# A change to a kernel

A Trainium2 kernel in Tile for eight cores. Each change is traced through the code before it is run; then its result is given, and at the end why.

## The inputs

From the reference program:

~~~python
kernel_name = 'mk_rec_standalone_d1_rec_eca47e'
def setup_float32(seed: int = 0):
    np.random.seed(seed)
    _w = jnp.asarray
    def _rec_inputs():
        import jax
        import jax.numpy as jnp
        _rk = jax.random.key(0)
        r_x = -0.000520686 + 1.00062 * jax.random.normal(jax.random.fold_in(_rk, 1), (4096, 32, 16), jnp.float32)
        return r_x
    r_x = _rec_inputs()
    def _L0_rec_setup():
        import jax, jax.numpy as jnp
        import numpy as np
        EPS = 1e-05
        ROWS, FIELDS, EMB = (4096, 32, 16)
        def _batchnorm(h, gamma, beta):
            mean = jnp.mean(h, axis=(0, 2), keepdims=True)
            var = jnp.var(h, axis=(0, 2), keepdims=True)
            return (h - mean) * jax.lax.rsqrt(var + EPS) * gamma[None, :, None] + beta[None, :, None]
        def _cin_layer(out, x, W, b, gamma, beta):
            r, _, e = x.shape
            h = jnp.einsum('rne,rfe->rnfe', out, x).reshape(r, -1, e)
            h = jnp.einsum('rce,oc->roe', h, W) + b[None, :, None]
            return _batchnorm(h, gamma, beta)
        key = jax.random.key(0)
        k = jax.random.split(key, 5)
        x = jax.random.normal(k[0], (ROWS, FIELDS, EMB), dtype=jnp.float32)
        W1 = jax.random.normal(k[1], (128, 1024), dtype=jnp.float32) * (1.0 / np.sqrt(1024))
        b1 = jax.random.normal(k[2], (128,), dtype=jnp.float32) * 0.01
        W2 = jax.random.normal(k[3], (128, 2048), dtype=jnp.float32) * (1.0 / np.sqrt(2048))
        b2 = jax.random.normal(k[4], (128,), dtype=jnp.float32) * 0.01
        g1 = jnp.ones((128,), jnp.float32)
        beta1 = jnp.zeros((128,), jnp.float32)
        g2 = jnp.ones((128,), jnp.float32)
        beta2 = jnp.zeros((128,), jnp.float32)
        return {'x': x, 'W1': W1, 'b1': b1, 'g1': g1, 'beta1': beta1, 'W2': W2, 'b2': b2, 'g2': g2, 'beta2': beta2}
    _L0_rec_all = _L0_rec_setup()
    _L0_rec_in = {k: v for k, v in _L0_rec_all.items() if k in ('W1', 'b1', 'g1', 'beta1', 'W2', 'b2', 'g2', 'beta2', )}
    del _L0_rec_all
    return {
        "r_x": r_x,
        "L0_rec_W1": _L0_rec_in["W1"],
        "L0_rec_b1": _L0_rec_in["b1"],
        "L0_rec_g1": _L0_rec_in["g1"],
        "L0_rec_beta1": _L0_rec_in["beta1"],
        "L0_rec_W2": _L0_rec_in["W2"],
        "L0_rec_b2": _L0_rec_in["b2"],
        "L0_rec_g2": _L0_rec_in["g2"],
        "L0_rec_beta2": _L0_rec_in["beta2"],
    }
def setup_inputs():
    return {k: jnp.asarray(v).astype(jnp.bfloat16) for k, v in setup_float32(0).items()}
~~~

## The kernel

This version passes the check below. Lines that stand in the diff are not repeated here, as marked.

~~~python
from concourse import mybir
import concourse.bass as bass
MARKS = (0, 1, 2, 3, 8, 12, 16)
GROUPS = [(0, 1, 3), (0, 4, 3), (1, 4, 3), (2, 4, 3), (4, 5, 1), (3, 4, 3)]
POOL_GROUP = 5
ALL = [list(range(8))]
EPS = 1e-5
NTOK = 65536.0
def input_shard_spec():
    return {"r_x": (("core_a", "core_b", "hbm"), None, None)}
def kernel(tc, ins, outs):
    nc = tc.nc
    bf, f32 = mybir.dt.bfloat16, mybir.dt.float32
    A = mybir.ActivationFunctionType
    O = mybir.AluOpType
    X = mybir.AxisListType.X
    E = mybir.EngineType
    x, out = ins["r_x"], outs[0]
    diffs = set([0])
    for i, j, n in GROUPS:
        for k in range(n):
            d = (MARKS[j + k] - MARKS[i]) % 32
            diffs.add(min(d, 32 - d))
    assert diffs == set(range(17))
    with (
        tc.sbuf_pool(name="cst", bufs=1) as cp,
        tc.sbuf_pool(name="wrk", bufs=1) as wp,
        tc.tile_pool(name="dr", bufs=1, space=bass.MemoryType.DRAM) as dp,
        tc.psum_pool(name="ps", bufs=1) as pp,
        tc.manual_schedule(engines={E.PE, E.DVE, E.Activation, E.Pool, E.SP}),
    ):
        early = tc.sbuf_pool(name="early", bufs=1)
        ep = early.__enter__()
        cnt = [0]
        def psum(shape, dtype, bank):
            cnt[0] += 1
            return pp.tile(shape, dtype, name=f"ps{cnt[0]}", offset=2048 * bank)
        def p1_tile():
            return ep.tile([128, 3, 512], bf, name="p1", tag="p1", bufs=7)
        def psq_tile():
            return ep.tile([128, 1, 512], bf, name="psq", tag="psq", bufs=2)
        spare = {"p1": [p1_tile()], "psq": [psq_tile()]}
        wz = ep.tile([128, 512], bf, name="wz")
        nc.vector.memset(wz[:], 0.0)
        def keep_warm(n, bank):
            pz = psum([128, 512], f32, bank)
            for _ in range(n):
                nc.tensor.matmul(pz[:], lhsT=wz[:, 0:128], rhs=wz[:], start=True, stop=True)
        xs = ep.tile([128, 4, 32, 16], bf, name="xs")
        xv = x.rearrange("(p a) f e -> p a (f e)", a=4)
        w1 = ep.tile([128, 1024], bf, name="w1")
        w2 = ep.tile([128, 2048], bf, name="w2")
        nc.sync.dma_start(out=xs[:, 0].rearrange("p f e -> p (f e)"), in_=xv[:, 0])
        nc.scalar.dma_start(out=w1[:], in_=ins["L0_rec_W1"][:, :])
        nc.scalar.dma_start(out=w2[:], in_=ins["L0_rec_W2"][:, :])
        nc.sync.dma_start(out=xs[:, 1:4].rearrange("p a f e -> p a (f e)"), in_=xv[:, 1:4])
        warm = cp.tile([128, 1], f32, name="warm")
        nc.vector.memset(warm[:], 1.0)
        nc.scalar.activation(out=warm[:], in_=warm[:], func=A.Sqrt)
        ident = cp.tile([128, 128], bf, name="ident")
        nc.gpsimd.memset(ident[:], 1.0)
        nc.gpsimd.affine_select(out=ident[:], in_=ident[:], compare_op=O.is_equal, fill=0.0, base=0,
                                pattern=[[-1, 128]], channel_multiplier=1)
        perm = ep.tile([128, 6, 4, 32], bf, name="perm")
        idq = ident[:].rearrange("p (q f) -> p q f", q=4)
        for n_, m in enumerate(MARKS[1:]):
            nc.vector.tensor_copy(out=perm[:, n_, :, 0 : 32 - m], in_=idq[:, :, m:32])
            nc.vector.tensor_copy(out=perm[:, n_, :, 32 - m : 32], in_=idq[:, :, 0:m])
# ... lines 69 to 74 stand in the diff
            nc.gpsimd.affine_select(out=e16[:], in_=e16[:], compare_op=O.not_equal, fill=1.0, base=-16 * i,
                                    pattern=[[-1, 16], [0, 8]], channel_multiplier=1)
        mask4 = cp.tile([64, 4], f32, name="mask4")
        nc.gpsimd.memset(mask4[:], 1.0)
        nc.gpsimd.affine_select(out=mask4[:], in_=mask4[:], compare_op=O.is_ge, fill=0.0, base=0,
                                pattern=[[-16, 4]], channel_multiplier=1)
        nc.gpsimd.affine_select(out=mask4[:], in_=mask4[:], compare_op=O.is_ge, fill=0.0, base=15,
                                pattern=[[16, 4]], channel_multiplier=-1)
        m1 = cp.tile([8, 128], bf, name="m1")
        nc.gpsimd.memset(m1[:], 1.0)
        nc.gpsimd.affine_select(out=m1[:], in_=m1[:], compare_op=O.is_equal, fill=0.0, base=0,
                                pattern=[[0, 16], [1, 8]], channel_multiplier=-1)
        m2 = cp.tile([8, 4, 4, 4, 8], bf, name="m2")
        m2f = m2[:].rearrange("b j q g h -> b (j q g h)")
        nc.gpsimd.memset(m2[:], 0.0)
        for j in range(4):
            nc.gpsimd.memset(m2[:, j, :, j, :], -1.0 / NTOK)
        nc.gpsimd.affine_select(out=m2f, in_=m2f, compare_op=O.is_equal, fill=0.0, base=0,
                                pattern=[[0, 64], [1, 8]], channel_multiplier=-1)
        we = ep.tile([128, 48, 48], bf, name="we")
        w1v = w1[:].rearrange("o (u v) -> o u v", u=32)
        def wdiag(u0, v0):
            return bass.AP(we.tensor, 48 * u0 + v0, [list(we.ap[0]), [49, 32]])
        wslot, pairs = {}, [None] * 17
        n0 = 1
        for g, (i, j, n) in enumerate(GROUPS):
            for k in range(n):
                half = (MARKS[j + k] - MARKS[i]) % 32 == 16
                wslot[g, k] = 16 if half else n0
                pairs[wslot[g, k]] = (MARKS[i], MARKS[j + k])
                n0 += not half
# ... lines 106 to 112 stand in the diff
                    nc.tensor.transpose(dst[32 * q : 32 * q + 32, 128 * k : 128 * k + 128], xs[:, a, :, 4 * k + q], ident[:])
        def rotmm(a, n, bank):
            t = psum([128, 512], f32, bank)
            nc.tensor.matmul(t[:], lhsT=perm[:, n].rearrange("p q f -> p (q f)"), rhs=xt[:, a], start=True, stop=True)
            return rt[a][:, n], t[:]
        psq0 = ep.tile([128, 1, 512], bf, name="psq0")
        keep_warm(5, 5)
        px = [psum([128, 1024], bf, b) for b in (7, 6)]
        xpose(px[0][:, 0:512], 0)
        nc.vector.tensor_copy(out=xt[:, 0], in_=px[0][:, 0:512])
        rots = [rotmm(0, n, n) for n in range(3)]
        xpose(px[1][:, 0:512], 1)
        rots.append(rotmm(0, 3, 3))
        nc.scalar.copy(out=rots[0][0], in_=rots[0][1])
        nc.scalar.copy(out=rots[1][0], in_=rots[1][1])
        rots.append(rotmm(0, 4, 0))
        nc.scalar.copy(out=rots[2][0], in_=rots[2][1])
        rots.append(rotmm(0, 5, 1))
        nc.vector.tensor_copy(out=we[:, 0:32, 0:32], in_=w1v)
        nc.vector.tensor_copy(out=we[:, 0:32, 32:48], in_=we[:, 0:32, 0:16])
        nc.vector.tensor_copy(out=we[:, 32:48], in_=we[:, 0:16])
        nc.vector.tensor_copy(out=xt[:, 1], in_=px[1][:, 0:512])
        xpose(px[1][:, 512:1024], 2)
        nc.vector.tensor_copy(out=xt[:, 2], in_=px[1][:, 512:1024])
        nc.scalar.copy(out=rots[3][0], in_=rots[3][1])
        nc.scalar.copy(out=rots[4][0], in_=rots[4][1])
        xd1 = [None] + [dp.tile([4, 64, 512], bf, name=f"xd1_{a}") for a in range(1, 4)]
        xd2 = [dp.tile([32, 4, 512], bf, name=f"xd2_{a}") for a in range(4)]
        def spread(a):
            for h in range(2):
                nc.sync.dma_start(out=xd1[a][:, 32 * h : 32 * h + 32], in_=xt[:, a])
        def rotate(a):
            nc.sync.dma_start(out=rt[a][:, 0:3], in_=bass.AP(xd1[a].tensor, 512, [[64 * 512, 4], [512, 32], [1, 1536]]))
# ... lines 146 to 152 stand in the diff
            spread(3)
            rotate(2)
            rotate(3)
        spread(1)
        spread(2)
        rotate(1)
        write2(0)
        def xsrc(a, j):
            s = xd2[a][8 * j : 8 * j + 8]
            return s.rearrange("f q t -> f (q t)").unsqueeze(0).to_broadcast([16, 8, 2048])
        for b in range(4):
            pw = psum([128, 4, 128], f32, (4, 5, 6, 4)[b])
            for d in range(4 * b, 4 * b + 4):
                u, v = pairs[d]
                for n_, w_ in enumerate([(u, v), (v, u)] if d else [(0, 0)]):
                    for q in range(4):
                        nc.tensor.matmul(pw[32 * q : 32 * q + 32, d % 4], lhsT=wdiag(*w_), rhs=ident[:],
                                         start=n_ == 0, stop=n_ == (d > 0))
            nc.scalar.copy(out=w1t[:, 4 * b : 4 * b + 4], in_=pw[:])
            if b == 0:
                pw = psum([128, 128], bf, 2)
                for q in range(4):
# ... lines 175 to 185 stand in the diff
        for l in range(2):
            nc.gpsimd.tensor_scalar(out=bn[:, l : l + 1], in0=gb[:, 2 * l + 1 : 2 * l + 2], scalar1=NTOK, scalar2=None, op0=O.mult)
        b16 = cp.tile([128, 2], f32, name="b16")
        for l in range(2):
            nc.gpsimd.tensor_scalar(out=b16[:, l : l + 1], in0=gb[:, 2 * l + 1 : 2 * l + 2], scalar1=16.0, scalar2=None, op0=O.mult)
        bm = cp.tile([64, 4], f32, name="bm")
# ... lines 192 to 204 stand in the diff
        def sq(a):
            p = spare["psq"].pop() if spare["psq"] else psq_tile()
            nc.scalar.activation(out=p[:, 0], in_=src(a, 0, 1)[:, 0], func=A.Square)
            return p
        def prod(a, g):
            i, j, n = GROUPS[g]
            eng = nc.gpsimd if g == POOL_GROUP else nc.vector
            p = spare["p1"].pop() if spare["p1"] else p1_tile()
            in0 = src(a, i, 1)
# ... lines 214 to 232 stand in the diff
                f(a, n)
# ... lines 234 to 268 stand in the diff
        rcv1 = lp.tile([128, 8, 256], bf, name="rcv1")
        rA = lp.tile([128, 8, 384], bf, name="rA")
        rB = lp.tile([128, 8, 128], bf, name="rB")
        ot = lp.tile([128, 8, 4, 192], bf, name="ot")
# ... lines 273 to 292 stand in the diff
                nc.tensor.transpose(pw2[:, i, j], w2p[:, i, j], ident[:])
        psel = psum([128, 512], f32, 2)
# ... lines 295 to 355 stand in the diff
        w2n = cp.tile([128, 4, 4, 128], bf, name="w2n")
        for i in range(4):
            nc.vector.tensor_scalar(out=w2s[:, i], in0=w2t[:, i], scalar1=pe_[:, i : i + 1], scalar2=None, op0=O.mult)
# ... lines 359 to 373 stand in the diff
            for q in range(4):
                s = slice(32 * q, 32 * q + 32)
                nc.tensor.matmul(accq[q], lhsT=vt[s, :], rhs=xt[s, a, :], start=start, stop=stop)
        def chunk(accq, a, c, q, start, stop):
            nc.tensor.matmul(accq[q], lhsT=w2s[:, c // 4, c % 4, :],
# ... lines 379 to 416 stand in the diff
            else:
# ... lines 418 to 425 stand in the diff
                    for q in range(4):
                        chunk(accq, a, c, q, False, c == 15)
                evac2(acc, a)
                for c in range(16):
                    if c == 6:
# ... lines 431 to 441 stand in the diff
                    if u == 2:
                        unit_linear((4, 5))
                    if u != 1:
                        for c in range(16):
                            for v in (0, 1) if u == 0 else (u,):
                                lo, n = units[v]
# ... lines 448 to 455 stand in the diff
                    d = z[:, lo : lo + n]
                    while w > 128:
                        w //= 2
                        e = t[:, 512 - w : 512]
                        nc.vector.tensor_tensor(out=e, in0=d[:, 0:w], in1=d[:, w : 2 * w], op=O.add)
                        d = e
                    if u == 0:
# ... lines 463 to 471 stand in the diff
                ha = min(hi, 3)
                nc.vector.tensor_scalar(out=rA[:, r, 128 * lo : 128 * ha], in0=rA[:, r, 128 * lo : 128 * ha],
# ... lines 474 to 480 stand in the diff
                nc.scalar.copy(out=ot[:, r, lo:hi, 64:192], in_=pt[:, lo:hi])
                nc.sync.dma_start(out=ov[:, r, 192 * lo : 192 * hi], in_=ot[:, r, lo:hi].rearrange("p a c -> p (a c)"))
        late.__exit__(None, None, None)
~~~

## The check

Each version is built for the chip and then run in the instruction-level simulator with its race detector on. The run must end, and the outputs must be finite and agree with the reference within bounds. A version can fail by a data race, a semaphore race, a deadlock, NaN or inf, wrong values, a read of memory that it has not written, or a refusal by the build. The simulator fills memory that was never written with NaN and refuses most reads of bytes that still belong to an earlier tile. Tile gives a tile its slot at its first write; tiles of one tag take their slots in the order in which the code first writes them, while other ready work may be reordered; a deadlock over slots is found when the kernel is built.

## Change 1, to the kernel above

~~~diff
--- before.py
+++ after.py
@@ -69,6 +69,10 @@
         gb_raw = cp.tile([128, 4], bf, name="gb_raw")
         for k, nm in enumerate(("g1", "beta1", "g2", "beta2")):
             nc.sync.dma_start(out=gb_raw[:, k : k + 1], in_=ins["L0_rec_" + nm][:].unsqueeze(1))
+        gd_raw = cp.tile([128, 2], bf, name="gd_raw")
+        for h in range(2):
+            for k, nm in enumerate(("g1", "beta1")):
+                nc.sync.dma_start(out=gd_raw[64 * h : 64 * h + 64, k : k + 1], in_=ins["L0_rec_" + nm][64:128].unsqueeze(1))
         e16 = cp.tile([64, 128], f32, name="e16")
         nc.gpsimd.memset(e16[:], 0.0)
         for i in range(4):
@@ -106,7 +110,8 @@
         pairs[0] = (0, 0)
         rt = [ep.tile([128, 6, 512], bf, name=f"rt{a}") for a in range(4)]
         xt = cp.tile([128, 4, 512], bf, name="xt")
-        w1t = cp.tile([128, 17, 128], bf, name="w1t")
+        w1t = ep.tile([128, 17, 128], bf, name="w1t")
+        w2p = ep.tile([128, 4, 4, 128], bf, name="w2p")
         def xpose(dst, a):
             for k in range(4):
                 for q in range(4):
@@ -146,7 +151,12 @@
             for m in (4, 5, 6):
                 nc.sync.dma_start(out=rt[a][:, m - 1], in_=xd1[a][:, MARKS[m] : MARKS[m] + 32])
         def write2(a):
-            nc.sync.dma_start(out=xd2[a][:].rearrange("f q t -> q f t"), in_=xt[:, a])
+            if a < 3:
+                nc.sync.dma_start(out=xd2[a][:].rearrange("f q t -> q f t"), in_=xt[:, a])
+                return
+            for g in range(2):
+                nc.sync.dma_start(out=xd2[a][:].rearrange("f q t -> f (q t)").rearrange("f (g q t) -> g q f t", g=2, q=4)[g],
+                                  in_=xt[:, a, 256 * g : 256 * g + 256])
         def rest_of_x():
             xpose(px[0][:, 512:1024], 3)
             nc.scalar.copy(out=xt[:, 3], in_=px[0][:, 512:1024])
@@ -175,11 +185,19 @@
                     nc.tensor.transpose(pw[32 * q : 32 * q + 32], wdiag(*pairs[16]), ident[:])
                 nc.scalar.copy(out=w1t[:, 16], in_=pw[:])
                 nc.scalar.activation(out=psq0[:, 0], in_=xt[:, 0], func=A.Square)
-        stp = [[cp.tile([128, 10], f32, name=f"stp{l}{k}") for k in range(2)] for l in range(2)]
+        stp = [[cp.tile([128, (11, 13)[l]], f32, name=f"stp{l}{k}") for k in range(2)] for l in range(2)]
+        sdt = [cp.tile([128, 6], f32, name=f"sdt{k}") for k in range(2)]
         for l in range(2):
             nc.gpsimd.memset(stp[l][0][:], 0.0)
             nc.gpsimd.memset(stp[l][1][:], 0.0)
-            nc.gpsimd.memset(stp[l][1][:, 7:8], EPS / 8.0)
+            nc.gpsimd.memset(stp[l][1][:, (10, 12)[l] : (11, 13)[l]], EPS / 8.0)
+            nc.gpsimd.memset(sdt[l][:], 0.0)
+        nc.gpsimd.memset(sdt[1][64:128, 4:5], EPS / 8.0)
+        gd = cp.tile([128, 2], f32, name="gd")
+        nc.gpsimd.tensor_copy(out=gd[:, 0:1], in_=gd_raw[:, 0:1])
+        nc.gpsimd.tensor_scalar(out=gd[:, 1:2], in0=gd_raw[:, 1:2], scalar1=16.0, scalar2=None, op0=O.mult)
+        dup = cp.tile([128, 64], bf, name="dup")
+        nc.gpsimd.tensor_tensor(out=dup[:], in0=ident[:, 0:64], in1=ident[:, 64:128], op=O.add)
         gb = cp.tile([128, 4], f32, name="gb")
         nc.gpsimd.tensor_copy(out=gb[:], in_=gb_raw[:])
         bn = cp.tile([128, 2], f32, name="bn")
@@ -192,13 +210,14 @@
         nc.gpsimd.tensor_scalar(out=bm[:], in0=mask4[:], scalar1=bn[0:64, 0:1], scalar2=None, op0=O.mult)
         zs = {}
         def newz(l, a):
-            zs[l, a] = wp.tile([128, 2048], bf, name="z", tag="z", bufs=5)
+            zs[l, a] = wp.tile([128, 2048], bf, name="z", tag="z", bufs=7)
             return zs[l, a]
-        def esum(z, dst, lo):
+        def esum(z, dst, lo, n=2048):
             t = wp.tile([128, 1024], bf, name="tree", tag="tree", bufs=1)
-            nc.vector.tensor_tensor(out=t[lo:], in0=z[lo:, 0:1024], in1=z[lo:, 1024:2048], op=O.add)
-            nc.vector.tensor_tensor(out=t[lo:, 0:512], in0=t[lo:, 0:512], in1=t[lo:, 512:1024], op=O.add)
-            nc.vector.tensor_tensor(out=t[lo:, 0:256], in0=t[lo:, 0:256], in1=t[lo:, 256:512], op=O.add)
+            nc.vector.tensor_tensor(out=t[lo:, 0 : n // 2], in0=z[lo:, 0 : n // 2], in1=z[lo:, n // 2 : n], op=O.add)
+            while n > 512:
+                n //= 2
+                nc.vector.tensor_tensor(out=t[lo:, 0 : n // 2], in0=t[lo:, 0 : n // 2], in1=t[lo:, n // 2 : n], op=O.add)
             nc.vector.tensor_tensor(out=dst, in0=t[lo:, 0:128], in1=t[lo:, 128:256], op=O.add)
         def src(a, m, n):
             return rt[a][:, m - 1 : m - 1 + n] if m else xt[:, a : a + 1]
@@ -214,19 +233,37 @@
             eng.tensor_tensor(out=p[:, 0:n], in0=in0.to_broadcast([128, n, 512]) if n > 1 else in0,
                               in1=src(a, j, n), op=O.mult)
             return p
-        def l1mm(acc, p, d, k, first, last):
+        def l1mm(acc, p, d, k, first, last, half=None):
             for q in range(4):
                 s = slice(32 * q, 32 * q + 32)
-                nc.tensor.matmul(acc[q], lhsT=w1t[s, d, :], rhs=p[s, k, :],
-                                 start=first, stop=last)
+                if half is None:
+                    nc.tensor.matmul(acc[q], lhsT=w1t[s, d, :], rhs=p[s, k, :], start=first, stop=last)
+                    continue
+                for g in range(2):
+                    nc.tensor.matmul(acc[q][64 * g : 64 * g + 64, 256 * half : 256 * half + 256],
+                                     lhsT=w1t[s, d, 64 * half : 64 * half + 64], rhs=p[s, k, 256 * g : 256 * g + 256],
+                                     start=first, stop=last)
+        def bank_sum(t, z, dst):
+            nc.vector.tensor_scalar(out=z, in0=t, scalar1=1.0, scalar2=0.0, op0=O.mult, op1=O.add, accum_out=dst)
+        def bank_id(t, z, dst):
+            nc.scalar.activation(out=z, in_=t, func=A.Identity, accum_out=dst)
+        def bank_sq(t, dst):
+            n = t.shape[1]
+            junk = cp.tile([128, 512], bf, name="junk", tag="junk", bufs=2)
+            nc.scalar.activation(out=junk[:, 0:n], in_=t, func=A.Square, scale=1.0 / 256.0, accum_out=dst)
         hx, xx = {}, {}
         def load_x(a, j):
             xx[a, j] = wp.tile([128, 2048], bf, name="xx", tag="xx", bufs=8)
             nc.sync.dma_start(out=xx[a, j][:], in_=xsrc(a, j))
         def load_h(a, i):
             hx[a, i] = wp.tile([128, 2048], bf, name="hx", tag="hx", bufs=8)
-            nc.sync.dma_start(out=hx[a, i][:],
-                              in_=zs[0, a][16 * i : 16 * i + 16, :].unsqueeze(1).to_broadcast([16, 8, 2048]))
+            if a < 3:
+                nc.sync.dma_start(out=hx[a, i][:],
+                                  in_=zs[0, a][16 * i : 16 * i + 16, :].unsqueeze(1).to_broadcast([16, 8, 2048]))
+                return
+            for g in range(2):
+                nc.sync.dma_start(out=hx[a, i][:, 1024 * g : 1024 * g + 1024],
+                                  in_=zs[0, a][64 * g + 16 * i : 64 * g + 16 * i + 16, 0:1024].unsqueeze(1).to_broadcast([16, 8, 1024]))
         def load_xh(a, part=slice(0, 8)):
             for f, n in (((load_x, 0), (load_h, 0), (load_x, 1), (load_x, 2), (load_x, 3),
                           (load_h, 1), (load_h, 2), (load_h, 3))[part]):
@@ -234,35 +271,37 @@
         sqs = {0: psq0}
         for a in range(4):
             bank = 4 * (a % 2)
-            if a < 3:
+            if a < 2:
                 acc = psum([128, 2048], f32, bank)
                 accq = [acc[:, 512 * q : 512 * q + 512] for q in range(4)]
             else:
-                acc3 = [psum([128, 512], f32, bank + q) for q in range(4)]
-                accq = [t[:] for t in acc3]
+                accq = [psum([128, 512], f32, bank + q)[:] for q in range(4)]
             ps = {0: prod(a, 0)}
             if a == 0:
                 nc.vector.tensor_copy(out=rots[5][0], in_=rots[5][1])
             ps[POOL_GROUP] = prod(a, POOL_GROUP)
             for g in range(1, 5):
                 ps[g] = prod(a, g)
-            l1mm(accq, sqs[a], 0, 0, True, False)
+            nc.vector.tensor_copy(out=w2p[:, a].rearrange("o j (n f) -> o j n f", n=16),
+                                  in_=w2[:, 512 * a : 512 * a + 512].rearrange("o (n j f) -> o j n f", n=16, j=4))
+            half = 0 if a == 3 else None
+            l1mm(accq, sqs[a], 0, 0, True, False, half)
             for g in range(6):
                 for k in range(GROUPS[g][2]):
-                    l1mm(accq, ps[g], wslot[g, k], k, False, g == 5 and k == 2)
+                    l1mm(accq, ps[g], wslot[g, k], k, False, g == 5 and k == 2, half)
                 if (a, g) == (0, 0):
                     rest_of_x()
             if a < 3:
                 sqs[a + 1] = sq(a + 1)
                 z = newz(0, a)
-                nc.scalar.activation(out=z[:], in_=acc[:], func=A.Identity, accum_out=stp[0][0][:, a : a + 1])
+            if a < 2:
+                bank_id(acc[:], z[:], stp[0][0][:, a : a + 1])
                 nc.scalar.activation(out=acc[:], in_=acc[:], func=A.Square, scale=1.0 / 256.0,
                                      accum_out=stp[0][1][:, a : a + 1])
+            elif a == 2:
+                acc2 = accq
+        acc3, ps3 = accq, ps
         load_xh(0, slice(0, 6))
-        w2p = cp.tile([128, 4, 4, 128], bf, name="w2p")
-        for i in range(4):
-            nc.gpsimd.tensor_copy(out=w2p[:, i].rearrange("o j (n f) -> o j n f", n=16),
-                                  in_=w2[:, 512 * i : 512 * i + 512].rearrange("o (n j f) -> o j n f", n=16, j=4))
         early.__exit__(None, None, None)
         late = tc.tile_pool(name="late", bufs=1, reuse_waits="tile")
         lp = late.__enter__()
@@ -273,20 +312,18 @@
         P2 = {}
         def prod2(a, c):
             P2[a, c] = lp.tile([128, 2048], bf, name="p2", tag="p2", bufs=16)
-            eng = nc.gpsimd if c % 4 == 3 and (a, c) not in ((0, 3), (3, 11), (3, 15)) else nc.vector
+            eng = nc.gpsimd if c % 4 == 3 and (a, c) not in ((0, 3), (3, 11), (3, 15)) or (a, c) == (0, 0) else nc.vector
             eng.tensor_tensor(out=P2[a, c][:], in0=hx[a, c // 4][:], in1=xx[a, c % 4][:], op=O.mult)
+        z2, z3 = zs[0, 2], newz(0, 3)
+        s2c = lambda k, q: stp[0][k][:, 2 + q : 3 + q]
+        bank_id(acc2[0], z2[:, 0:512], s2c(0, 0))
+        bank_sq(acc2[0], s2c(1, 0))
+        bank_sq(acc2[1], s2c(1, 1))
+        for q in (2, 3, 1):
+            bank_sum(acc2[q], z2[:, 512 * q : 512 * q + 512], s2c(0, q))
+        for q in (2, 3):
+            bank_sq(acc2[q], s2c(1, q))
         prod2(0, 0)
-        prod2(0, 1)
-        def bank_sum(l, t, z, lo, col):
-            n = t.shape[1]
-            nc.vector.tensor_scalar(out=z[:, lo : lo + n], in0=t[:], scalar1=1.0, scalar2=0.0,
-                                    op0=O.mult, op1=O.add, accum_out=stp[l][0][:, col : col + 1])
-        def bank_sq(l, t, col):
-            n = t.shape[1]
-            junk = cp.tile([128, 512], bf, name="junk", tag="junk", bufs=2)
-            nc.scalar.activation(out=junk[:, 0:n], in_=t[:], func=A.Square, scale=1.0 / 256.0,
-                                 accum_out=stp[l][1][:, col : col + 1])
-        z = newz(0, 3)
         pw2 = psum([128, 4, 4, 128], bf, 0)
         for i in range(4):
             for j in range(4):
@@ -295,61 +332,70 @@
         nc.tensor.matmul(psel[:], lhsT=m1[:], rhs=m2f, start=True, stop=True)
         sel = cp.tile([128, 4, 128], bf, name="sel")
         for q in range(4):
-            bank_sum(0, acc3[q], z, 512 * q, 3 + q)
-            bank_sq(0, acc3[(q + 2) % 4], 3 + (q + 2) % 4)
+            bank_sum(acc3[q][:, 0:256], z3[:, 256 * q : 256 * q + 256], stp[0][0][:, 6 + q : 7 + q])
+            r = (q + 2) % 4
+            bank_sq(acc3[r][:, 0:256], stp[0][1][:, 6 + r : 7 + r])
+        l1mm(acc3, sqs[3], 0, 0, True, False, 1)
+        for g in range(6):
+            for k in range(GROUPS[g][2]):
+                l1mm(acc3, ps3[g], wslot[g, k], k, False, g == 5 and k == 2, 1)
         w2t = cp.tile([128, 4, 4, 128], bf, name="w2t")
         nc.scalar.copy(out=w2t[:].rearrange("p i j o -> p (i j o)"), in_=pw2[:].rearrange("p i j o -> p (i j o)"))
-        pd = psum([128, 512], f32, 3)
-        for a in range(4):
-            for b in range(16):
-                nc.tensor.matmul(pd[64:128, 128 * a : 128 * a + 128], lhsT=ident[:, 64:128],
-                                 rhs=zs[0, a][:, 128 * b : 128 * b + 128], start=b == 0, stop=b == 15)
-        def gather(dst, src_, l):
+        nc.scalar.copy(out=sel[:].rearrange("p j f -> p (j f)"), in_=psel[:])
+        def gather(dst, *parts):
             with tc.collective(replica_groups=ALL, shared_outs=[dst[:]], sems=1) as cc:
                 (recv,) = cc.sems
-                n = cc.remote_dma_broadcast_einops(dst[:], src_[:], remote_sem=recv, repeat="R p f -> S p R f")
+                n = 0
+                for o, i in parts:
+                    n += cc.remote_dma_broadcast_einops(o, i, remote_sem=recv, repeat="R p f -> S p R f")
                 cc.wait_inc(recv, n, acquire=[dst[:]])
         def stats_out(l):
             st = cp.tile([128, 2], f32, name=f"st{l}")
-            for k in range(2):
-                nc.vector.tensor_reduce(out=st[:, k : k + 1], in_=stp[l][k][:], op=O.add, axis=X)
-            sta = cp.tile([128, 8, 2], f32, name=f"sta{l}")
-            gather(sta, st, l)
+            sta = cp.tile([128, 2, 8, 2], f32, name=f"sta{l}")
+            if l == 0:
+                for k in range(2):
+                    nc.vector.tensor_reduce(out=st[0:64, k : k + 1], in_=stp[l][k][0:64], op=O.add, axis=X)
+                for k in range(2):
+                    nc.vector.tensor_reduce(out=st[64:128, k : k + 1], in_=stp[l][k][64:128, 6:10], op=O.add, axis=X)
+                gather(sta, (sta[0:64, 0], st[0:64]), (sta[0:64, 1], st[64:128]))
+            else:
+                for k in range(2):
+                    nc.vector.tensor_reduce(out=st[:, k : k + 1], in_=stp[l][k][:], op=O.add, axis=X)
+                gather(sta, (sta[:, 0], st[:]))
             return sta
-        def stats_in(l, sta):
-            tot = cp.tile([128, 2], f32, name=f"tot{l}")
-            nc.vector.tensor_reduce(out=tot[:], in_=sta[:].rearrange("p r k -> p k r"), op=O.add, axis=X)
-            v = cp.tile([128, 2], f32, name=f"v{l}")
-            nc.vector.scalar_tensor_tensor(out=v[:, 0:1], in0=tot[:, 0:1], scalar=1.0 / NTOK / NTOK, in1=tot[:, 0:1],
+        def stats_in(nm, sta, p, h):
+            tot = cp.tile([128, 2], f32, name=f"tot{nm}")
+            nc.vector.tensor_reduce(out=tot[p], in_=sta[p, 0:h].rearrange("p h r k -> p k (h r)"), op=O.add, axis=X)
+            v = cp.tile([128, 2], f32, name=f"v{nm}")
+            nc.vector.scalar_tensor_tensor(out=v[p, 0:1], in0=tot[p, 0:1], scalar=1.0 / NTOK / NTOK, in1=tot[p, 0:1],
                                            op0=O.mult, op1=O.mult)
-            nc.vector.tensor_scalar(out=v[:, 0:1], in0=tot[:, 1:2], scalar1=v[:, 0:1], scalar2=EPS,
+            nc.vector.tensor_scalar(out=v[p, 0:1], in0=tot[p, 1:2], scalar1=v[p, 0:1], scalar2=EPS,
                                     op0=O.subtract, op1=O.max)
-            nc.scalar.activation(out=v[:, 0:1], in_=v[:, 0:1], func=A.Sqrt)
-            nc.vector.reciprocal(out=v[:, 1:2], in_=v[:, 0:1])
-            return tot, v[:, 1:2]
-        def affine(l, tot, rstd, lo):
-            ab = cp.tile([128, 3], f32, name=f"ab{l}")
-            p = slice(lo, 128)
-            nc.vector.tensor_scalar(out=ab[p, 2:3], in0=tot[p, 0:1], scalar1=-16.0 / NTOK, scalar2=None, op0=O.mult)
-            nc.vector.tensor_scalar(out=ab[p, 0:1], in0=rstd[p], scalar1=gb[p, 2 * l : 2 * l + 1], scalar2=None, op0=O.mult)
-            nc.vector.scalar_tensor_tensor(out=ab[p, 1:2], in0=ab[p, 2:3], scalar=ab[p, 0:1], in1=b16[p, l : l + 1],
+            nc.scalar.activation(out=v[p, 0:1], in_=v[p, 0:1], func=A.Sqrt)
+            nc.vector.reciprocal(out=v[p, 1:2], in_=v[p, 0:1])
+            return tot, v[p, 1:2]
+        def affine(nm, tot, rstd, gam, bet16):
+            ab = cp.tile([128, 3], f32, name=f"ab{nm}")
+            nc.vector.tensor_scalar(out=ab[:, 2:3], in0=tot[:, 0:1], scalar1=-16.0 / NTOK, scalar2=None, op0=O.mult)
+            nc.vector.tensor_scalar(out=ab[:, 0:1], in0=rstd, scalar1=gam, scalar2=None, op0=O.mult)
+            nc.vector.scalar_tensor_tensor(out=ab[:, 1:2], in0=ab[:, 2:3], scalar=ab[:, 0:1], in1=bet16,
                                            op0=O.mult, op1=O.add)
             return ab
         sta = stats_out(0)
-        prod2(0, 2)
-        tot, rstd = stats_in(0, sta)
-        gate = dp.tile([128, 16], f32, name="gate")
-        nc.sync.dma_start(out=gate[:], in_=sta[:].rearrange("p r k -> p (r k)"))
+        prod2(0, 1)
+        tot, rstd = stats_in("h", sta, slice(0, 64), 2)
+        gate = dp.tile([64, 32], f32, name="gate")
+        nc.sync.dma_start(out=gate[:], in_=sta[0:64].rearrange("p h r k -> p (h r k)"))
         load_xh(0, slice(6, 8))
         for a in range(1, 4):
             write2(a)
         load_xh(1)
         sn4 = cp.tile([64, 2, 4], f32, name="sn4")
-        nc.vector.tensor_scalar(out=sn4[:, 0], in0=mask4[:], scalar1=rstd[0:64], scalar2=gb[0:64, 0:1], op0=O.mult, op1=O.mult)
-        pe_ = psum([128, 8], f32, 1)
+        nc.vector.tensor_scalar(out=sn4[:, 0], in0=mask4[:], scalar1=rstd, scalar2=gb[0:64, 0:1], op0=O.mult, op1=O.mult)
+        pe_ = psum([128, 8], f32, 3)
         nc.tensor.matmul(pe_[:, 0:4], lhsT=e16[:], rhs=sn4[:, 0], start=True, stop=True)
         nc.vector.scalar_tensor_tensor(out=sn4[:, 1], in0=sn4[:, 0], scalar=tot[0:64, 0:1], in1=bm[:], op0=O.mult, op1=O.subtract)
-        pe2 = psum([128, 8], f32, 0)
+        pe2 = psum([128, 8], f32, 2)
         nc.tensor.matmul(pe2[:, 0:4], lhsT=e16[:], rhs=sn4[:, 1], start=True, stop=True)
         sc = cp.tile([128, 2, 4], f32, name="sc")
         w2s = cp.tile([128, 4, 4, 128], bf, name="w2s")
@@ -359,15 +405,15 @@
         nc.scalar.copy(out=sc[:, 1], in_=pe2[:, 0:4])
         for i in range(4):
             nc.scalar.activation(out=w2n[:, i], in_=w2t[:, i], func=A.Copy, scale=sc[:, 1, i : i + 1])
-        nc.scalar.copy(out=sel[:].rearrange("p j f -> p (j f)"), in_=psel[:])
         load_xh(2)
         load_xh(3)
-        for c in range(3, 8):
-            prod2(0, c)
-        t1 = affine(0, tot, rstd, 64)
-        for c in range(8, 16):
+        for q in range(4):
+            bank_id(acc3[q][:, 256:512], z3[:, 1024 + 256 * q : 1280 + 256 * q], sdt[0][:, q : q + 1])
+            bank_sq(acc3[q][:, 256:512], sdt[1][:, q : q + 1])
+        for c in range(2, 16):
             prod2(0, c)
         vt = cp.tile([128, 128], bf, name="vt")
+        ab_h = cp.tile([128, 1], f32, name="ab_h")
         d2a = cp.tile([128, 384], bf, name="d2a")
         d2b = cp.tile([128, 128], bf, name="d2b")
         def linear(accq, a, start, stop):
@@ -379,38 +425,44 @@
                              rhs=P2[a, c][:, 512 * q : 512 * q + 512], start=start, stop=stop)
         def evac2(acc, a):
             z = newz(1, a)
-            nc.scalar.activation(out=z[:], in_=acc[:], func=A.Identity, accum_out=stp[1][0][:, a : a + 1])
+            nc.scalar.activation(out=z[:], in_=acc[:], func=A.Identity, accum_out=stp[1][0][:, 3 + a : 4 + a])
             nc.scalar.activation(out=acc[:], in_=acc[:], func=A.Square, scale=1.0 / 256.0,
-                                 accum_out=stp[1][1][:, a : a + 1])
-        y1 = cp.tile([128, 512], bf, name="y1")
-        nc.scalar.activation(out=y1[64:128], in_=pd[64:128], func=A.Identity, scale=t1[64:128, 0:1], bias=t1[64:128, 1:2])
-        snd1 = cp.tile([128, 256], bf, name="snd1")
-        acc = psum([128, 2048], f32, 4)
-        accq = [acc[:, 512 * q : 512 * q + 512] for q in range(4)]
-        for c in range(16):
+                                 accum_out=stp[1][1][:, 3 + a : 4 + a])
+        acc = [psum([128, 512], f32, q) for q in range(4)]
+        accq = [t[:] for t in acc]
+        for c in range(3):
+            for q in range(3):
+                chunk(accq, 0, c, q, c == 0, False)
+        for c in range(3):
+            chunk(accq, 0, c, 3, c == 0, False)
+        for c in range(3, 16):
             for q in range(4):
-                chunk(accq, 0, c, q, c == 0, False)
+                chunk(accq, 0, c, q, False, False)
             if c == 9:
-                pv = psum([128, 128], f32, 1)
+                pv = psum([128, 128], f32, 4)
                 for k in range(16):
                     nc.tensor.matmul(pv[:], lhsT=sel[:, k % 4, :], rhs=w2n[:, k // 4, k % 4, :], start=k == 0, stop=k == 15)
                 nc.scalar.copy(out=vt[:], in_=pv[:])
-                py = psum([128, 256], bf, 0)
-                for b in range(4):
-                    nc.tensor.transpose(py[:, 64 * b : 64 * b + 64], y1[64:128, 128 * b : 128 * b + 128], ident[64:128, 64:128])
-                nc.scalar.copy(out=snd1[:], in_=py[:])
         linear(accq, 0, False, True)
-        evac2(acc, 0)
+        z = newz(1, 0)
+        for q in range(4):
+            bank_id(accq[q], z[:, 512 * q : 512 * q + 512], stp[1][0][:, q : q + 1])
+            bank_sq(accq[q], stp[1][1][:, q : q + 1])
+        std = cp.tile([128, 2], f32, name="std")
+        for k in range(2):
+            nc.vector.tensor_reduce(out=sdt[k][64:128, 5:6], in_=stp[0][k][64:128, 0:6], op=O.add, axis=X)
+        for k in range(2):
+            nc.vector.tensor_reduce(out=std[:, k : k + 1], in_=sdt[k][:], op=O.add, axis=X)
         for c in range(16):
             prod2(1, c)
         ov = out.rearrange("(r p a) c -> p r (a c)", r=8, p=128)
         for a in range(1, 4):
             if a < 3:
-                acc = psum([128, 2048], f32, 4 * ((a + 1) % 2))
+                acc = psum([128, 2048], f32, 4 * (a % 2))
                 accq = [acc[:, 512 * q : 512 * q + 512] for q in range(4)]
             else:
                 units = [(0, 512), (512, 512), (1024, 512), (1536, 256), (1792, 128), (1920, 128)]
-                acc3 = [psum([128, n], f32, b) for b, (lo, n) in enumerate(units)]
+                acc3 = [psum([128, n], f32, (4 + b) % 8) for b, (lo, n) in enumerate(units)]
                 accq = [t[:] for t in acc3]
             if a < 3:
                 linear(accq, a, True, False)
@@ -418,8 +470,12 @@
                 def unit_linear(us):
                     for u in us:
                         lo, n = units[u]
-                        p = slice(lo // 512 * 32, lo // 512 * 32 + 32)
-                        nc.tensor.matmul(accq[u], lhsT=vt[p, :], rhs=xt[p, 3, lo % 512 : lo % 512 + n], start=True, stop=False)
+                        for o in range(0, n, 256):
+                            g, q, r = (lo + o) // 1024, (lo + o) // 256 % 4, (lo + o) % 256
+                            w = min(n, 256)
+                            p = slice(32 * q, 32 * q + 32)
+                            nc.tensor.matmul(accq[u][:, o : o + w], lhsT=vt[p, :], rhs=xt[p, 3, 256 * g + r : 256 * g + r + w],
+                                             start=True, stop=False)
                 unit_linear(range(4))
             if a < 3:
                 for c in range(16):
@@ -431,11 +487,23 @@
                         esum(zs[1, a - 1], d2a[:, 128 * (a - 1) : 128 * a], 0)
                     prod2(a + 1, c)
                 if a == 1:
-                    gather(rcv1, snd1, 0)
-                    nc.gpsimd.tensor_copy(out=ot[:, :, :, 0:64], in_=rcv1[:].rearrange("p r (a c) -> p r a c", a=4))
+                    staD = cp.tile([128, 2, 8, 2], f32, name="staD")
+                    gather(staD, *[(staD[o : o + 64, (64 - i) // 64], std[i : i + 64]) for o in (0, 64) for i in (0, 64)])
             else:
                 esum(zs[1, 2], d2a[:, 256:384], 0)
-                gather(rA, d2a, 1)
+                gather(rA, (rA[:], d2a[:]))
+                totd, rstdd = stats_in("d", staD, slice(0, 128), 2)
+                t1 = affine("d", totd, rstdd, gd[:, 0:1], gd[:, 1:2])
+                d1 = cp.tile([128, 512], bf, name="d1")
+                for b in range(3):
+                    esum(zs[0, b], d1[64:128, 128 * b : 128 * b + 128], 64)
+                esum(zs[0, 3][:, 1024:2048], d1[:, 384:512], 0, 1024)
+                nc.vector.tensor_scalar(out=ab_h[:], in0=t1[:, 1:2], scalar1=0.5, scalar2=None, op0=O.mult)
+                nc.vector.tensor_scalar(out=d1[64:128, 0:384], in0=d1[64:128, 0:384], scalar1=t1[64:128, 0:1],
+                                        scalar2=t1[64:128, 1:2], op0=O.mult, op1=O.add)
+                nc.vector.tensor_scalar(out=d1[:, 384:512], in0=d1[:, 384:512], scalar1=t1[:, 0:1], scalar2=ab_h[:],
+                                        op0=O.mult, op1=O.add)
+                snd1 = cp.tile([128, 256], bf, name="snd1")
                 z = newz(1, 3)
                 t = wp.tile([128, 1024], bf, name="tree", tag="tree", bufs=1)
                 for u, (lo, n) in enumerate(units):
@@ -448,8 +516,17 @@
                                 nc.tensor.matmul(accq[v], lhsT=w2s[:, c // 4, c % 4, :], rhs=P2[3, c][:, lo : lo + n],
                                                  start=False, stop=c == 15)
                     lo, n = units[u]
-                    bank_sum(1, acc3[u], z, lo, 3 + u)
-                    bank_sq(1, acc3[u], (3, 4, 5, 6, 8, 9)[u])
+                    if u == 3:
+                        py = psum([128, 256], f32, 2)
+                        for b in range(3):
+                            nc.tensor.matmul(py[:, 64 * b : 64 * b + 64], lhsT=d1[64:128, 128 * b : 128 * b + 128],
+                                             rhs=ident[64:128, 64:128], start=True, stop=True)
+                        nc.tensor.matmul(py[:, 192:256], lhsT=d1[:, 384:512], rhs=dup[:], start=True, stop=True)
+                        nc.scalar.copy(out=snd1[:], in_=py[:])
+                        gather(rcv1, (rcv1[:], snd1[:]))
+                        nc.gpsimd.tensor_copy(out=ot[:, :, :, 0:64], in_=rcv1[:].rearrange("p r (a c) -> p r a c", a=4))
+                    bank_sum(acc3[u][:], z[:, lo : lo + n], stp[1][0][:, 6 + u : 7 + u])
+                    bank_sq(acc3[u][:], stp[1][1][:, 6 + u : 7 + u])
                     if u == 5:
                         sta = stats_out(1)
                     w = n
@@ -463,9 +540,9 @@
                         nc.vector.tensor_copy(out=t[:, 0:128], in_=d)
                     else:
                         nc.vector.tensor_tensor(out=d2b[:] if u == 5 else t[:, 0:128], in0=t[:, 0:128], in1=d, op=O.add)
-        gather(rB, d2b, 2)
-        tot, rstd = stats_in(1, sta)
-        s2 = affine(1, tot, rstd, 0)
+        gather(rB, (rB[:], d2b[:]))
+        tot, rstd = stats_in("2", sta, slice(0, 128), 1)
+        s2 = affine("2", tot, rstd, gb[:, 2:3], b16[:, 1:2])
         bank = 0
         for r in range(8):
             for lo, hi in ((0, 2), (2, 4)) if r == 0 else ((0, 4),):
@@ -474,7 +551,7 @@
                                         scalar1=s2[:, 0:1], scalar2=s2[:, 1:2], op0=O.mult, op1=O.add)
                 if hi == 4:
                     nc.vector.tensor_scalar(out=rB[:, r], in0=rB[:, r], scalar1=s2[:, 0:1], scalar2=s2[:, 1:2], op0=O.mult, op1=O.add)
-                pt = psum([128, 4, 128], bf, 4 + bank % 4)
+                pt = psum([128, 4, 128], bf, 2 + bank % 4)
                 bank += 1
                 for a in range(lo, hi):
                     nc.tensor.transpose(pt[:, a], rA[:, r, 128 * a : 128 * a + 128] if a < 3 else rB[:, r], ident[:])
~~~

### Trace

1. Hunks in order.
 - `gd_raw`: g1 and beta1, rows 64..127, loaded onto both partition halves.
 - `w1t`, `w2p` move from `cp` to `ep`.
 - `write2(3)` stores `xd2[3]` as (g q t).
 - `stp` widths become 11 and 13; `sdt`, `gd`, `dup` are new.
 - Tag `z` goes from 5 to 7 slots; `esum` takes a width.
 - `l1mm` gains `half`; `load_h(3)` reads by halves.
 - Layer 1, a=2 and a=3, use four one-bank tiles each; a=3 runs half 0, then half 1 after `early.__exit__`.
 - `stats_out`/`stats_in`/`gather` are regrouped, with `staD` added; `pd` and `y1` are removed; the first layer-2 `acc` moves to banks 0..3.
 - `unit_linear` is split into 256-column matmuls; the units sit in banks 4,5,6,7,0,1.
 - `py` becomes f32 in bank 2; `pt` uses banks 2..5.

2. Half layout. `acc[q][64 * g : 64 * g + 64, 256 * half : ...]` takes `rhs=p[s, k, 256 * g : ...]`. For q=0, g=1, half=0, partitions 64..127 hold channels 0..63 for tokens 256..511. `z3[:, 256 * q : ...]` keeps that order, and `load_h(3, i)` copies `zs[0, a][64 * g + 16 * i ...]` to columns 1024g. So hx is ordered (g,q,t). `write2(3)` gives xd2[3] the same order. The product operands agree.

3. Do the two g matmuls clear each other's bits? The first matmul for g=0 clears quadrants 0 and 1, the one for g=1 quadrants 2 and 3. The Trainium skill's PSUM page gives the zero region as the whole 2 KiB bank times the quadrants written, so they are separate. Half 1's start clears bits for columns 0..255 as well, but those sums are finished and data is not cleared. The four q row tiles go to four banks. Nothing lost here.

4. Half 1 writes a bank whose columns 0..255 are read by `bank_sum` and `bank_sq`. Those reads are issued before `l1mm(acc3, sqs[3], 0, 0, True, False, 1)`, on the same tile, and same-bank accesses by two engines within a tensor are serialised. No race follows.

5. Early tiles after exit: half 1 reads `w1t`, `ps3` and `sqs[3]`, and the transposes read `w2p`, after `early.__exit__`. Late tiles reuse the space with `reuse_waits="tile"`. The first late write among the printed lines is `prod2(0, 0)`, now on Pool. If its slot overlies one of these tiles it waits for PE; PE waits for DVE and ACT evacuations, and none of these printed instructions waits on that product. Thus no cycle is visible. How a pool treats a read after its exit is not shown by any printed line; this stays a secondary risk.

6. Slots of tag `z`: four layer-1 tiles plus (1,0), (1,1), (1,2) fill seven. `newz(1, 3)` needs a free slot, and zs[1,0], whose last read, `esum(zs[1, a - 1], ...)` with a=1, precedes it, leaves one. `d1`, `t1` and `ab_h` are also written there before use. The slot closes.

7. Statistics. `stp[0]` has columns 0,1 for a=0,1, 2..5 for a=2, 6..9 for half 0, and 10 for EPS. Partitions 64..127 of columns 6..9 belong to channels 0..63 and are sent to `sta[0:64, 1]`. Columns 0..5 of partitions 64..127 go into `sdt[k][64:128, 5:6]`. For `staD`, the pairs o=0,i=0 to slot 1 and o=0,i=64 to slot 0, likewise for o=64, fill all 128 partitions and both slots. Layer 2 uses columns 0..3, 4, 5, 6..11, and 12 for EPS. All counts match their widths, and the memsets cover the rest.

8. PSUM reuse: `pw2` is 4096 bytes in banks 0,1; `psel` in 2, copied to `sel` before `pe2` uses bank 2; `pe_` in 3. Layer-2 `acc` for a=0 takes 0..3 after those readers. `pv` takes bank 4 after the half-1 evacuations. a=1 takes 4..7 and a=2 takes 0..3. The units then take 4..7,0,1, `py` takes 2. These are ordered tile reuses.

9. `unit_linear`, run by hand. For u=0, lo=0, n=512, `range(0, n, 256)` gives o=0 and o=256.
 - o=0: g=0, q=0, r=0; `accq[0][:, 0:256]`, operands on partitions 0..31, `start=True, stop=False`.
 - o=256: q=1; `accq[0][:, 256:512]`, operands on partitions 32..63, again `start=True`.
 Both outputs cover all 128 partitions of bank 4. The second start therefore clears the bits of columns 0..255 and sets only those of 256..511. Does anything restore the bits before accumulation? The only later matmuls into the unit are chunks with `start=False, stop=c == 15` over `lo : lo + n`. Chunk c=0 finds clear bits in columns 0..255 and overwrites. The linear term there vanishes; columns 256..511 keep theirs.

10. Other units: u=1 has q=2 then q=3, and loses q=2. u=2, lo=1024, has g=1, q=0 then q=1, and loses q=0. u=3..5 have n of 256 or 128, one trip each, and keep their term. So 768 of 2048 columns of a=3 lack `vt`·x. That term carries the layer-1 mean and bias correction folded into `w2n`. Diagonal products have mean near 1 with W1 entries near 1/32, so a channel mean is roughly 0.18 of its spread. Neither sum over e nor the batch norm removes such an error; it reaches about 18 percent of the signal in the affected parts.

11. The same pair also writes one bank from row tiles 0 and 32 with no wait between. The tiling rules leave two TensorE writes from different row tiles into one bank to software, and on the chip they can raise a collision. The old code used one row tile per unit. Whether the race detector sees two accesses of one engine is not shown, so this is possible where step 9 is certain.

12. `py` also has several starts in one bank, but each column group is a single finished matmul, so cleared bits do no harm. `dup` is the sum of two identity halves, and `ab_h` halves the bias before the halves are added. These values are right.

13. Ranking: on a chip, the lost partial sum in units 0..2 occurs on every schedule and stays finite. The row-tile conflict in the same lines comes next, then the reads after the pool's exit. The forecast is a run that ends with wrong values in the layer-2 part of the output.

Verdict before the run: it gives wrong values (chance of passing: 23 in 100).

### Result

The version failed with a data race.

~~~text
concourse.bass_interp.WorkerRaceCondition: Worker process crashed during simulation: 1 (exit code 1), 2 (exit code 1), 3 (exit code 1), 4 (exit code 1), 5 (exit code 1), 6 (exit code 1), 7 (exit code 1), 8 (exit code 1)
Worker 1 raised bass_rust.PsumBankConflict: PSUM bank conflict (core 0): PE WRITE(ps36_1610) and the earlier PE WRITE(ps36_1610) both use PSUM bank 4, partitions 0-31, and nothing orders them: the earlier instruction is PE instruction #1836 and engine PE is only synchronized with PE instructions through #1698. PSUM collision: two Tensor Engine matmuls from different row tiles (stationary operands at SBUF partitions 0 and 32, tiling mode 32x128) write the same PSUM bank quadrant (partitions 0-127 and 0-127) without ordering. The PE array runs different row tiles of one tiling mode concurrently; [cut]
Prior Instruction I-1616 :  PE Matmult wait:S[Activation_88]>=56 out=[dt.float32@ps36_1610_set:[[512, 128], [1, 256]]] in=[dt.bfloat16@xt_183_set+1536:[[2048, 32], [1, 256]], dt.bfloat16@vt_1240_set:[[128, 32], [1, 128]]] start_tensor_calc=True stop_tensor_calc=False tile_size=(32, 128) tile_position=(0, 0) ldweights=False  layer=timed_kernel
Current Instruction I-1617 :  PE Matmult out=[dt.float32@ps36_1610_set+256:[[512, 128], [1, 256]]] in=[dt.bfloat16@xt_183_set+67072:[[2048, 32], [1, 256]], dt.bfloat16@vt_1240_set+4096:[[128, 32], [1, 128]]] start_tensor_calc=True stop_tensor_calc=False tile_size=(32, 128) tile_position=(32, 0) ldweights=False  layer=timed_kernel
Prior Instruction Traceback:
File "kernel.py", line 479, in kernel
unit_linear(range(4))
File "kernel.py", line 477, in unit_linear
nc.tensor.matmul(accq[u][:, o : o + w], lhsT=vt[p, :], rhs=xt[p, 3, 256 * g + r : 256 * g + r + w],
~~~

## Trying a fix

Step 11 found this fault: the two `start=True` matmuls into `ps36_1610` are the o=0 and o=256 trips for unit 0, stationary operands at partitions 0 and 32, both in bank 4 without ordering. Step 9 names their second harm. A repair needs one row tile per unit, and one start per unit keeps the linear term.

~~~diff
--- before.py
+++ after.py
@@ -471,10 +471,6 @@
                     for u in us:
                         lo, n = units[u]
-                        for o in range(0, n, 256):
-                            g, q, r = (lo + o) // 1024, (lo + o) // 256 % 4, (lo + o) % 256
-                            w = min(n, 256)
-                            p = slice(32 * q, 32 * q + 32)
-                            nc.tensor.matmul(accq[u][:, o : o + w], lhsT=vt[p, :], rhs=xt[p, 3, 256 * g + r : 256 * g + r + w],
-                                             start=True, stop=False)
+                        p = slice(lo // 512 * 32, lo // 512 * 32 + 32)
+                        nc.tensor.matmul(accq[u], lhsT=vt[p, :], rhs=xt[p, 3, lo % 512 : lo % 512 + n], start=True, stop=False)
                 unit_linear(range(4))
             if a < 3:
@@ -514,6 +510,9 @@
                             for v in (0, 1) if u == 0 else (u,):
                                 lo, n = units[v]
-                                nc.tensor.matmul(accq[v], lhsT=w2s[:, c // 4, c % 4, :], rhs=P2[3, c][:, lo : lo + n],
-                                                 start=False, stop=c == 15)
+                                for o in range(0, n, 256):
+                                    w = min(n, 256)
+                                    s = 1024 * ((lo + o) // 256 % 2) + 256 * (lo // 512) + (lo + o) % 256
+                                    nc.tensor.matmul(accq[v][:, o : o + w], lhsT=w2s[:, c // 4, c % 4, :], rhs=P2[3, c][:, s : s + w],
+                                                     start=False, stop=c == 15)
                     lo, n = units[u]
                     if u == 3:
~~~

Each unit now has one linear matmul from one row tile, and its start covers the whole unit. The chunks pick the (g,q,t) product columns into (q,g,t) order without a start; the sums over e and the statistics ignore block order. Units 0 to 2 take two chunk matmuls per c. The remaining risk is a fault in code reached only now, such as `py`, the `rcv1` gather or the reuse of early space, or a numeric bound. Chance of passing: 82 in 100.

The patched version stopped with an error in the simulator.

~~~text
concourse.bass_interp.WorkerFailure: Worker process crashed during simulation: 1 (exit code 1), 3 (exit code 1), 4 (exit code 1), 5 (exit code 1), 6 (exit code 1), 7 (exit code 1)
Worker 1 raised RuntimeError: I-1727: start=False matmul into ps36_1610 outside an open accumulation group in that PSUM bank (none started, already stopped, or the data belongs to another group): missing start=True?
(The other workers' errors are in this exception's `raised`, and on stderr.)
~~~

### A second try, on top of the first

The first fault is gone: the message names no collision, and unit 0 has one start. The patch fell short in its stop flags. The message says that I-1727, a `start=False` matmul, reaches `ps36_1610` outside an open group. The linear matmul opens one group over 512 columns. Each chunk of unit 0 is then two matmuls, o=0 and o=256, and both carried `stop=c == 15`. At c=15 the o=0 matmul likely closed the bank's group, and the o=256 matmul followed it as a continuation of nothing. Units 1 and 2 are written by the same line; units 3 to 5 have one trip. A repair can put the stop on the last matmul of the unit alone; a new start would clear the bits and lose the sum.

~~~diff
--- before.py
+++ after.py
@@ -514,5 +514,5 @@
                                     s = 1024 * ((lo + o) // 256 % 2) + 256 * (lo // 512) + (lo + o) % 256
                                     nc.tensor.matmul(accq[v][:, o : o + w], lhsT=w2s[:, c // 4, c % 4, :], rhs=P2[3, c][:, s : s + w],
-                                                     start=False, stop=c == 15)
+                                                     start=False, stop=c == 15 and o + w == n)
                     lo, n = units[u]
                     if u == 3:
~~~

With the stop only where `o + w == n` at c=15, the group opened by the linear matmul stays open through both halves of the last chunk, and units 3 to 5 keep their single stop. The risk is that the simulator counts the first 256 columns as never stopped when `bank_sum` reads them; the message speaks of a group per bank, which weighs against that. Code after unit 0, such as `py` and the `rcv1` gather, may still have run in no test so far. Chance of passing: 77 in 100.

The patched version passed the check.

The pass confirms that one row tile per unit ends the collision and that moving the stop ends the group error; the patched version was not run on a chip. The patch cures the fault, adds no wait and keeps the half layout. It gives up the single chunk matmul per `c` in units 0 to 2, now two of 256 columns. The column order of `z` was checked only through the whole run. The first try called one row tile per unit a need, but the rule also allows two row tiles in one bank with a wait between them.

## Why change 1 failed

Two TensorE writes from different row tiles of one tiling mode may not go to one PSUM bank quadrant at the same time. The rule is on the Trainium skill's PSUM page, and the ordering is left to software; queue order is all that Tile gives them.

Before the change, `lo // 512 * 32` took one row group per unit, so each bank had one row tile for its linear term.

The second fault came from the first patch. The simulator takes a matmul with `stop=True` that writes all 128 partitions as the end of the accumulation group in its bank, even when it covers half of the columns, and refuses a later `start=False` there. One stop, on the last matmul of the unit, satisfies it. On a chip the stop flag has no observable effect, by the same page, so that error was one of bookkeeping.

A chip would be harmed by the first fault: the page reports error 1004 for such pairs at 4 or more fp32 columns, and these have 256.

The trace in hindsight. Step 11 named the exact pair, but steps 11 and 13 ranked it below the lost sum. Step 11 said "Whether the race detector sees two accesses of one engine is not shown", and so treated the conflict as merely possible. The check fails a data race, and the result files this PSUM bank conflict under that heading. Back-to-back matmuls from two row tiles of one tiling mode with no wait are unordered on every schedule. The run meets that pair before any output is compared, so the data race is reported ahead of any wrong value.

Step 9's arithmetic stands: the second `start=True` clears the whole bank's bits, and 3 · 256 = 768 columns would lose the term. That outcome, and step 10's 18 percent, were not run. The patched version lacks both harms, since each unit has a single start from a single row tile. The reads after the pool's exit, left open in step 5, stand in the patched version too, and it passed.

To carry over. When a change makes matmuls take their operands from different row tiles of one tiling mode, by splitting one matmul's columns or otherwise, check that no two of them write the same PSUM bank quadrant without a wait. Rank that unordered pair ahead of any wrong value it also causes. When a matmul that ends a group is split into column pieces on the same partitions of one bank, put the stop on the last piece alone.
